# A change to a kernel

A Trainium2 kernel in Tile for eight cores. Each change is traced through the code before it is run; then its result is given, and at the end why.

## The inputs

From the reference program:

~~~python
kernel_name = 'mk_flamingo_gated_d1_seqx_r4_a84ed0'
~~~

The reference program's inputs, by name, type and shape, before any split over the cores:

~~~text
x: bfloat16 [1, 2048, 256]
ctx_768: bfloat16 [1, 1601, 192]
g_xattn: bfloat16 [1]
g_ffn: bfloat16 [1]
L0_xattn_Wq: bfloat16 [256, 256]
L0_xattn_bq: bfloat16 [256]
L0_xattn_Wk: bfloat16 [192, 256]
L0_xattn_bk: bfloat16 [256]
L0_xattn_Wv: bfloat16 [192, 256]
L0_xattn_bv: bfloat16 [256]
L0_xattn_W1: bfloat16 [256, 512]
L0_xattn_b1: bfloat16 [512]
L0_xattn_W2: bfloat16 [512, 256]
L0_xattn_b2: bfloat16 [256]
L0_ffn_Wg: bfloat16 [256, 16]
L0_ffn_bg: bfloat16 [16]
L0_ffn_w1: bfloat16 [16, 256, 256]
L0_ffn_b1: bfloat16 [16, 1]
L0_ffn_w2: bfloat16 [16, 256, 256]
L0_ffn_b2: bfloat16 [16, 1]
L0_ffn_w3: bfloat16 [16, 256, 256]
L0_ffn_b3: bfloat16 [16, 1]
~~~

## The kernel

This version passes the check below. Parts that the changes do not touch are left out, as marked.

~~~python
import concourse.tile as tile
from concourse import bass
from concourse import mybir
from concourse.libnrt import PhysicalAddress, get_dma_mask_from_physical, logical_to_physical_core_id
from concourse.kernels.custom_comms.mesh import tile_mesh_allgather_device
F32 = mybir.dt.float32
BF16 = mybir.dt.bfloat16
I32 = mybir.dt.int32
ALU = mybir.AluOpType
ACT = mybir.ActivationFunctionType
AX = mybir.AxisListType
GROUPS = [list(range(8))]
NTOK = 256
NKEY = 1601
KT = 13
NH = 16
NE = 16
CAP = 64
R = 24
C = 32
EPS = 1e-5
CHUNKS = ((0, 2), (2, 5))
LEAN = (0, 1, 2, 3, 4, 5, 33, 34, 37)
LIM2 = 240.0 ** 2
class CountingPE:
    def __init__(self, pe):
        self.pe, self.cols = pe, 0.0
    def matmul(self, out, lhsT, rhs, **kw):
        n = 1
        for d in rhs.shape[1:]:
            n *= d
        self.cols += n * lhsT.shape[0] / 128
        return self.pe.matmul(out, lhsT=lhsT, rhs=rhs, **kw)
    def transpose(self, out, in_, ident):
        self.cols += in_.shape[0] * in_.shape[0] / 128
        return self.pe.transpose(out, in_, ident)
def input_shard_spec():
    return {"x": (None, ("core_a", "core_b", "hbm"), None)}
def robust(tc, nc, ins, out, P, Q):
    V, S, G, T = nc.vector, nc.scalar, nc.gpsimd, nc.tensor
    C = 64
    with (
        tc.sbuf_pool(name="r_const", bufs=1) as cp,
        tc.sbuf_pool(name="r_work", bufs=1) as wp,
        tc.sbuf_pool(name="r_rot", bufs=3) as rp,
        tc.psum_pool(name="r_ps", bufs=2) as pp,
    ):
        x_sb = wp.tile([128, 2, 256], BF16, name="r_x_sb")
        nc.sync.dma_start(out=x_sb[:], in_=ins["x"][0].rearrange("(t p) d -> p t d", p=128))
        ctx_sb = wp.tile([128, KT, 192], BF16, name="r_ctx_sb")
        ctx = ins["ctx_768"][0]
        nc.scalar.dma_start(out=ctx_sb[:, 0:4, :], in_=ctx[0:512].rearrange("(k p) d -> p k d", p=128))
        wk_a = wp.tile([128, 256], BF16, name="r_wk_a")
        wk_b = wp.tile([64, 256], BF16, name="r_wk_b")
        wv_a = wp.tile([128, 256], BF16, name="r_wv_a")
        wv_b = wp.tile([65, 256], BF16, name="r_wv_b")
        wq = wp.tile([128, 2, 256], BF16, name="r_wq")
        nc.sync.dma_start(out=wk_a[:], in_=ins[P + "Wk"][0:128])
        nc.sync.dma_start(out=wk_b[:], in_=ins[P + "Wk"][128:192])
        nc.scalar.dma_start(out=wq[:], in_=ins[P + "Wq"].rearrange("(k p) d -> p k d", p=128))
        nc.sync.dma_start(out=ctx_sb[:, 4:12, :], in_=ctx[512:1536].rearrange("(k p) d -> p k d", p=128))
        nc.sync.dma_start(out=ctx_sb[0:65, 12, :], in_=ctx[1536:1601])
        nc.sync.dma_start(out=wv_a[:], in_=ins[P + "Wv"][0:128])
        nc.sync.dma_start(out=wv_b[0:64], in_=ins[P + "Wv"][128:192])
        nc.sync.dma_start(out=wv_b[64:65], in_=ins[P + "bv"].unsqueeze(0))
        bq_b = wp.tile([128, 2], BF16, name="r_bq_b")
        nc.sync.dma_start(out=bq_b[:], in_=ins[P + "bq"].rearrange("(k p) -> p k", p=128))
        gx_b = wp.tile([128, 2], BF16, name="r_gx_b")
        nc.sync.dma_start(out=gx_b[:, 0:1], in_=ins["g_xattn"].partition_broadcast(128))
        nc.sync.dma_start(out=gx_b[:, 1:2], in_=ins["g_ffn"].partition_broadcast(128))
        w1p = wp.tile([128, 4, 512], BF16, name="r_w1p")
        G.memset(w1p[:], 0.0)
        w1v = ins[P + "W1"].rearrange("(g h d) o -> h d g o", h=4, d=16)
        for h in range(4):
            nc.sync.dma_start(out=w1p[32 * h : 32 * h + 16], in_=w1v[h])
        b1c_b = wp.tile([128, 4], BF16, name="r_b1c_b")
        nc.sync.dma_start(out=b1c_b[:], in_=ins[P + "b1"].rearrange("(k p) -> p k", p=128))
        w2f = wp.tile([128, 4, 256], BF16, name="r_w2f")
        nc.sync.dma_start(out=w2f[:], in_=ins[P + "W2"].rearrange("(k p) d -> p k d", p=128))
        b2r = wp.tile([1, 256], BF16, name="r_b2r")
        nc.sync.dma_start(out=b2r[:], in_=ins[P + "b2"].unsqueeze(0))
        wg_b = wp.tile([128, 2, 16], BF16, name="r_wg_b")
        nc.sync.dma_start(out=wg_b[:], in_=ins[Q + "Wg"].rearrange("(k p) e -> p k e", p=128))
        bg_b = wp.tile([128, 1], BF16, name="r_bg_b")
        bgv = ins[Q + "bg"].unsqueeze(1)
        for s in range(8):
            nc.sync.dma_start(out=bg_b[16 * s : 16 * s + 16], in_=bgv)
        eb = wp.tile([1, 2, 16], BF16, name="r_eb")
        nc.sync.dma_start(out=eb[:, 0, :], in_=ins[Q + "b1"].rearrange("e o -> o e"))
        nc.sync.dma_start(out=eb[:, 1, :], in_=ins[Q + "b2"].rearrange("e o -> o e"))
        eb3 = wp.tile([128, 8], BF16, name="r_eb3")
        b3v = ins[Q + "b3"].rearrange("(i two) o -> two (i o)", two=2)
# ... lines 93 to 95 left out
        for n in ("w1", "w2", "w3"):
# ... lines 97 to 102 left out
            we.append(w)
        idf = cp.tile([128, 128], F32, name="r_idf")
        G.memset(idf[:], 0.0)
        G.affine_select(out=idf[:], in_=idf[:], compare_op=ALU.not_equal, fill=1.0, base=0,
                        pattern=[[-1, 128]], channel_multiplier=1)
        idb = cp.tile([128, 128], BF16, name="r_idb")
        V.tensor_copy(idb[:], idf[:])
        pi = cp.tile([128, 1], I32, name="r_pi")
        G.iota(pi[:], pattern=[[0, 1]], base=0, channel_multiplier=1)
        par_i = cp.tile([128, 2], I32, name="r_par_i")
        V.tensor_scalar(out=par_i[:, 1:2], in0=pi[:], scalar1=4, scalar2=1,
                        op0=ALU.logical_shift_right, op1=ALU.bitwise_and)
        par = cp.tile([128, 2], F32, name="r_par")
        V.tensor_copy(par[:, 1:2], par_i[:, 1:2])
        V.tensor_scalar(out=par[:, 0:1], in0=par[:, 1:2], scalar1=-1.0, scalar2=1.0, op0=ALU.mult, op1=ALU.add)
# ... lines 118 to 123 left out
        G.affine_select(out=smask[:], in_=smask[:], compare_op=ALU.is_ge, fill=0.0, base=0,
                        pattern=[[-16, 8], [0, 8]], channel_multiplier=1)
        G.affine_select(out=smask[:], in_=smask[:], compare_op=ALU.is_ge, fill=0.0, base=15,
                        pattern=[[16, 8], [0, 8]], channel_multiplier=-1)
        e16 = cp.tile([128, 16], F32, name="r_e16")
        V.tensor_reduce(out=e16[:], in_=idf[:].rearrange("p (s e) -> p e s", e=16), axis=AX.X, op=ALU.add)
        esum = cp.tile([128, 8, 16], BF16, name="r_esum")
        V.tensor_copy(esum[:], e16[:].unsqueeze(1).to_broadcast([128, 8, 16]))
        iot = cp.tile([128, 64], F32, name="r_iot")
        G.iota(iot[:], pattern=[[1, 64]], base=0, channel_multiplier=0, allow_small_or_imprecise_dtypes=True)
# ... lines 134 to 140 left out
        S.activation(tg[:], gx_b[:], ACT.Tanh)
# ... lines 142 to 150 left out
        V.tensor_copy(wg[:], wg_b[:].unsqueeze(2).to_broadcast([128, 2, 8, 16]))
        ebr = cp.tile([1, 2, 16, 64], BF16, name="r_ebr")
        V.tensor_copy(ebr[:], eb[:].unsqueeze(3).to_broadcast([1, 2, 16, 64]))
        def ln_stats(src, name):
# ... lines 155 to 160 left out
            S.activation(rs[:], mv[:, :, 1], ACT.Ln, bias=epsc[:])
            S.activation(rs[:], rs[:], ACT.Exp, scale=-0.5)
# ... lines 163 to 170 left out
        for d in range(2):
            for t in range(2):
                T.transpose(tp[:, d, t * 128 : t * 128 + 128], xn[:, t, d * 128 : d * 128 + 128], idb[:])
# ... lines 174 to 189 left out
        for c in range(4):
# ... lines 191 to 193 left out
            for k in range(k0, k1):
                kn = min(128, NKEY - k * 128)
                o = (k - k0) * 128
                T.transpose(tA[:, 0, o : o + kn], ctx_sb[0:kn, k, 0:128], idb[0:kn, 0:kn])
                T.transpose(tA[0:64, 1, o : o + kn], ctx_sb[0:kn, k, 128:192], idb[0:kn, 0:kn])
            V.tensor_copy(ctA[:, k0 * 128 : k0 * 128 + n], tA[:, 0, 0:n])
            S.copy(ctB[0:64, k0 * 128 : k0 * 128 + n], tA[0:64, 1, 0:n])
# ... lines 201 to 219 left out
        for t in range(2):
# ... lines 221 to 231 left out
            for h in range(NH):
                V.tensor_scalar(out=dg[:, t, h, :], in0=idb[:], scalar1=mxn[:, t, h : h + 1], scalar2=None, op0=ALU.mult)
# ... lines 234 to 241 left out
        def scores(us):
# ... lines 243 to 253 left out
            S.activation(pt[0:kn, 0 : len(us)], sc[0:kn, 0 : len(us)], ACT.Exp, scale=0.25)
# ... lines 255 to 300 left out
        xb = wp.tile([128, 2, 256], BF16, name="r_xb")
# ... lines 302 to 304 left out
        V.tensor_copy(xb[:], xf[:])
# ... lines 306 to 316 left out
        V.tensor_scalar(out=lg[:], in0=lp[:], scalar1=bgc[:], scalar2=None, op0=ALU.add)
# ... lines 318 to 327 left out
        V.tensor_scalar(out=nmx[:], in0=send[:, 0:1], scalar1=-1.0, scalar2=None, op0=ALU.mult)
        V.memset(send[:, 64:72], 0.0)
        junk = wp.tile([128, 256], F32, name="r_junk")
        S.activation(junk[:], lg[:], ACT.Exp, bias=nmx[:], accum_out=send[:, 64:65])
        recv = wp.tile([128, 8, 72], F32, name="r_recv")
        tile_mesh_allgather_device(tc, recv[:], send[:], "R p f -> S p R f", replica_groups=GROUPS)
        gm = wp.tile([128, 1], F32, name="r_gm")
        V.tensor_reduce(out=gm[:], in_=recv[:, :, 0], axis=AX.X, op=ALU.max)
        ngm = wp.tile([128, 1], F32, name="r_ngm")
        V.tensor_scalar(out=ngm[:], in0=gm[:], scalar1=-1.0, scalar2=None, op0=ALU.mult)
        w8 = wp.tile([128, 8], F32, name="r_w8")
        S.activation(w8[:], recv[:, :, 0], ACT.Exp, bias=ngm[:])
        V.tensor_tensor(out=w8[:], in0=w8[:], in1=recv[:, :, 64], op=ALU.mult)
        den = wp.tile([128, 1], F32, name="r_den")
        V.tensor_reduce(out=den[:], in_=w8[:], axis=AX.X, op=ALU.add)
        V.reciprocal(den[:], den[:])
        pr = wp.tile([128, 256], F32, name="r_pr")
        S.activation(pr[:], lg[:], ACT.Exp, bias=ngm[:])
        V.tensor_scalar(out=pr[:], in0=pr[:], scalar1=den[:], scalar2=None, op0=ALU.mult)
        own3 = wp.tile([128, 8, 8], F32, name="r_own3")
        V.tensor_tensor(out=own3[:], in0=send[:, 0:64].rearrange("p (s j) -> p s j", j=8), in1=smask[:], op=ALU.mult)
        own = wp.tile([128, 8], F32, name="r_own")
        V.tensor_reduce(out=own[:], in_=own3[:].rearrange("p s j -> p j s"), axis=AX.X, op=ALU.add)
# ... lines 351 to 357 left out
        V.tensor_scalar(out=selc[:], in0=cnt[:], scalar1=float(CAP), scalar2=0.0, op0=ALU.is_lt, op1=ALU.add,
                        accum_out=sel1[:])
# ... lines 360 to 364 left out
        V.tensor_scalar(out=nm1[:], in0=np_[:, 0:1], scalar1=-1.0, scalar2=None, op0=ALU.add)
        oh = wp.tile([128, 64], F32, name="r_oh")
        thr = wp.tile([128, 1], F32, name="r_thr")
        V.tensor_scalar(out=oh[:], in0=iot[:], scalar1=nm1[:], scalar2=None, op0=ALU.is_equal)
        V.tensor_tensor(out=oh[:], in0=oh[:], in1=send[:, 0:64], op=ALU.mult)
        V.tensor_reduce(out=thr[:], in_=oh[:], axis=AX.X, op=ALU.add)
        has = wp.tile([128, 1], F32, name="r_has")
        V.tensor_scalar(out=has[:], in0=nm1[:], scalar1=0.0, scalar2=None, op0=ALU.is_ge)
        msk = wp.tile([128, 256], F32, name="r_msk")
        V.tensor_scalar(out=msk[:], in0=lg[:], scalar1=thr[:], scalar2=has[:], op0=ALU.is_ge, op1=ALU.mult)
        cum = wp.tile([128, 256], F32, name="r_cum")
        V.tensor_tensor_scan(out=cum[:], data0=on256[:], data1=msk[:], initial=0.0, op0=ALU.mult, op1=ALU.add)
        slot = wp.tile([128, 256], F32, name="r_slot")
        V.tensor_tensor(out=slot[:], in0=cum[:], in1=msk[:], op=ALU.mult)
# ... lines 379 to 386 left out
        io1 = cp.tile([128, 64], F32, name="r_io1")
        V.tensor_scalar(out=io1[:], in0=iot[:], scalar1=1.0, scalar2=None, op0=ALU.add)
        Sb = wp.tile([128, 2, 16, 64], BF16, name="r_Sb")
        for t in range(2):
            V.tensor_tensor(out=Sb[:, t], in0=io1[:].unsqueeze(1).to_broadcast([128, 16, 64]),
                            in1=sp[:, 0, t, :].unsqueeze(2).to_broadcast([128, 16, 64]), op=ALU.is_equal)
        xs = wp.tile([128, 2, 1024], BF16, name="r_xs")
        h1 = wp.tile([128, 2, 1024], BF16, name="r_h1")
# ... lines 395 to 398 left out
        vps = pp.tile([128, 8, 2], F32, tag="r_sm", name="r_vps")
        for i in range(8):
            for t in range(2):
                T.matmul(vps[:, i, :], lhsT=Sb[:, t, 2 * i : 2 * i + 2, :].rearrange("p e s -> p (e s)"),
                         rhs=prb[:, t, 2 * i : 2 * i + 2], start=(t == 0), stop=(t == 1), skip_group_check=True)
        vt = wp.tile([128, 8], F32, name="r_vt")
        V.tensor_scalar(out=vt[:], in0=vps[:, :, 0], scalar1=low[:, 0:1], scalar2=None, op0=ALU.mult)
        V.scalar_tensor_tensor(out=vs[:], in0=vps[:, :, 1], scalar=low[:, 1:2], in1=vt[:], op0=ALU.mult, op1=ALU.add)
        for c in range(2):
            cs = slice(512 * c, 512 * c + 512)
            gp = pp.tile([128, 2, 512], F32, tag="r_big", name="r_gp")
            for d in range(2):
                for t in range(2):
                    T.matmul(gp[:, d, :], lhsT=xb[:, t, d * 128 : d * 128 + 128],
                             rhs=Sb[:, t, 8 * c : 8 * c + 8, :].rearrange("p e s -> p (e s)"),
                             start=(t == 0), stop=(t == 1))
            V.tensor_copy(xs[:, :, cs], gp[:])
            src = xs
            for l, dst in ((0, h1), (1, h2)):
# ... lines 418 to 428 left out
                S.activation(dst[:, :, cs], lp_[:], ACT.Relu)
# ... lines 430 to 436 left out
            for i in range(4):
                I = 4 * c + i
                V.tensor_scalar(out=yS[:, I, :], in0=y3[:, i, :], scalar1=b3c[:, I : I + 1], scalar2=vs[:, I : I + 1],
                                op0=ALU.add, op1=ALU.mult)
            stp = pp.tile([128, 4, 256], BF16, tag="r_sm", name="r_stp")
            for i in range(4):
                for t in range(2):
                    T.transpose(stp[:, i, t * 128 : t * 128 + 128],
                                Sb[:, t, 8 * c + 2 * i : 8 * c + 2 * i + 2, :].rearrange("p e s -> p (e s)"), idb[:])
            S.copy(ST[:, 4 * c : 4 * c + 4, :], stp[:])
# ... lines 447 to 455 left out
        tile_mesh_allgather_device(tc, every[:], res[:].rearrange("p t d -> p (t d)"), "R p f -> S p R f", replica_groups=GROUPS)
# ... lines 457 to 470 left out
def fast(tc, nc, ins, out, P, Q, flag):
    V, S, G, T = nc.vector, nc.scalar, nc.gpsimd, CountingPE(nc.tensor)
    S.preload_act_table_set("natural_log_exp_and_others")
# ... lines 474 to 479 left out
    ):
# ... lines 481 to 491 left out
        load_ctx(S, 0, 2)
        nc.sync.dma_start(out=wk[:], in_=ins[P + "Wk"].rearrange("(k p) d -> p k d", p=96))
        S.dma_start(out=wq[:], in_=ins[P + "Wq"].rearrange("(k p) d -> p k d", p=128))
        nc.sync.dma_start(out=bqr[0:1], in_=ins[P + "bq"].unsqueeze(0))
        nc.sync.dma_start(out=wv[:], in_=ins[P + "Wv"].rearrange("(k p) d -> p k d", p=96))
        load_ctx(nc.sync, 2, 4)
        nc.sync.dma_start(out=ctx_sb[0:65, 4, :], in_=ctx[1536:1601])
        idb = cp.tile([128, 128], BF16, name="idb")
        G.memset(idb[:], 0.0)
        G.affine_select(out=idb[:], in_=idb[:], compare_op=ALU.not_equal, fill=1.0, base=0,
                        pattern=[[-1, 128]], channel_multiplier=1)
        pid = G.partition_id()
        ctx_own = wp.tile([128, 192], BF16, name="ctx_own")
        G.dma_start(out=ctx_own[:], in_=ctx[bass.ds(pid * 128 + 512, 128)])
        pi = cp.tile([128, 1], I32, name="pi")
        G.iota(pi[:], pattern=[[0, 1]], base=0, channel_multiplier=1)
        onb = cp.tile([128, 512], BF16, name="onb")
        V.memset(onb[:], 1.0)
        epsc = cp.tile([128, 1], F32, name="epsc")
        V.memset(epsc[:], EPS)
        ctT = wp.tile([96, 2, KT * 128], BF16, name="ctT")
        vA = wp.tile([128, KT, NH, 17], BF16, name="vA")
        G.memset(vA[:, :, :, 16:17], 1.0)
        vS = wp.tile([128, 8, 2, 17], BF16, name="vS")
        G.memset(vS[:], 0.0)
        G.memset(vS[0:64, :, 0, 16:17], 1.0)
        G.memset(vS[64:128, :, 1, 16:17], 1.0)
        kvs = wp.tile([128, 256 + 272], BF16, name="kvs")
        kvr = wp.tile([128, 8, 256 + 272], BF16, name="kvr")
        G.memset(kvs[:, 256:528].rearrange("p (h d) -> p h d", d=17)[:, :, 16:17], 1.0)
        par_i = cp.tile([128, 2], I32, name="par_i")
        par = cp.tile([128, 2], F32, name="par")
        gx_b = wp.tile([128, 2], BF16, name="gx_b")
        nc.sync.dma_start(out=gx_b[:, 0:1], in_=ins["g_xattn"].partition_broadcast(128))
        nc.sync.dma_start(out=gx_b[:, 1:2], in_=ins["g_ffn"].partition_broadcast(128))
        w1f = wp.tile([128, 2, 512], BF16, name="w1f")
        nc.sync.dma_start(out=w1f[:], in_=ins[P + "W1"].rearrange("(k p) d -> p k d", p=128))
        bvc = wp.tile([128, 2], BF16, name="bvc")
        nc.sync.dma_start(out=bvc[:], in_=ins[P + "bv"].rearrange("(k p) -> p k", p=128))
        b1r = wp.tile([1, 512], BF16, name="b1r")
        nc.sync.dma_start(out=b1r[:], in_=ins[P + "b1"].unsqueeze(0))
        w2f = wp.tile([128, 4, 256], BF16, name="w2f")
        nc.sync.dma_start(out=w2f[:], in_=ins[P + "W2"].rearrange("(k p) d -> p k d", p=128))
        b2r = wp.tile([1, 256], BF16, name="b2r")
        nc.sync.dma_start(out=b2r[:], in_=ins[P + "b2"].unsqueeze(0))
        wg_b = wp.tile([128, 2, 16], BF16, name="wg_b")
        nc.sync.dma_start(out=wg_b[:], in_=ins[Q + "Wg"].rearrange("(k p) e -> p k e", p=128))
        eb = wp.tile([1, 2, 16], BF16, name="eb")
        nc.sync.dma_start(out=eb[:, 0, :], in_=ins[Q + "b1"].rearrange("e o -> o e"))
        nc.sync.dma_start(out=eb[:, 1, :], in_=ins[Q + "b2"].rearrange("e o -> o e"))
        eb3 = wp.tile([128, 16], BF16, name="eb3")
        nc.sync.dma_start(out=eb3[:], in_=ins[Q + "b3"].rearrange("e o -> (e o)").partition_broadcast(128))
        we = [wp.tile([128, NE, 2, 256], BF16, name="e" + n) for n in ("w1", "w2", "w3")]
        idf = cp.tile([128, 128], F32, name="idf")
        G.tensor_copy(idf[:], idb[:])
        tri = cp.tile([128, 128], BF16, name="tri")
        G.affine_select(out=tri[:], in_=onb[:, 0:128], compare_op=ALU.is_ge, fill=0.0, base=0,
                        pattern=[[1, 128]], channel_multiplier=-1)
        def blockmask(name, n, w):
            t = cp.tile([128, n], F32, name=name)
            G.memset(t[:], 1.0)
            G.affine_select(out=t[:], in_=t[:], compare_op=ALU.is_ge, fill=0.0, base=0,
                            pattern=[[-w, n]], channel_multiplier=1)
            G.affine_select(out=t[:], in_=t[:], compare_op=ALU.is_ge, fill=0.0, base=w - 1,
                            pattern=[[w, n]], channel_multiplier=-1)
            return t
        smask = blockmask("smask", 8, 16)
        vm = blockmask("vm", 4, 32)
        blk = cp.tile([128, 2, 16], BF16, name="blk")
        G.memset(blk[:], 0.0)
        for j in range(2):
# ... lines 563 to 570 stand in the diff
        esum = cp.tile([128, 16], BF16, name="esum")
        tg = cp.tile([128, 2], F32, name="tg")
        ge = cp.tile([128, 2], F32, name="ge")
        b1g = cp.tile([128, 512], BF16, name="b1g")
        b2g = cp.tile([128, 256], BF16, name="b2g")
        G.memset(b1g[:], 0.0)
        G.memset(b2g[:], 0.0)
        w2g = cp.tile([128, 4, 256], BF16, name="w2g")
        b3c = cp.tile([128, 4], F32, name="b3c")
        b3t = cp.tile([128, 4, 4], F32, name="b3t")
        ebr = cp.tile([128, 2, 2, 8, C], BF16, name="ebr")
        G.memset(ebr[:], 0.0)
        wg = cp.tile([128, 2, 16], F32, name="wg")
        wgc = cp.tile([128, 2, 16], F32, name="wgc")
        xnT = wp.tile([128, 2, 2, 128], BF16, name="xnT")
        qbd = wp.tile([128, 2, 2, 2, 128], BF16, name="qbd")
        qpad = wp.tile([128, 2, 2, 4, 2, 128], BF16, name="qpad")
        m4 = blockmask("m4", 4, 32)
        kT = wp.tile([128, 2, KT * 128], BF16, name="kT")
        x1 = wp.tile([128, 2, 256], F32, name="x1")
        xb = wp.tile([128, 2, 256], BF16, name="xb")
        lgr = wp.tile([128, 2, 8, 16], F32, name="lgr")
        lgt = lgr[:, :, 0, :]
        lg = wp.tile([128, 2, 24 + 128], F32, name="lg")
        recv = wp.tile([128, 8, 28], F32, name="recv")
        nmx = wp.tile([128, 1], F32, name="nmx")
        class LN:
            def __init__(self, name):
                self.st = wp.tile([128, 6], F32, name=name + "_st")
                self.mv = wp.tile([128, 2], F32, name=name + "_mv")
                self.rs = wp.tile([128, 1], F32, name=name + "_rs")
            def stats(self, src):
                V.bn_stats(out=self.st[:], in_=src)
                V.bn_aggr(out=self.mv[:], in_=self.st[:])
            def rstd(self):
                self.rstd_a()
                self.rstd_b()
            def rstd_a(self):
                S.activation(self.rs[:], self.mv[:, 1:2], ACT.Ln, bias=epsc[:])
            def rstd_b(self):
                S.activation(self.rs[:], self.rs[:], ACT.Exp, scale=-0.5)
            def apply(self, dst, src):
                V.tensor_scalar(out=dst, in0=src, scalar1=self.mv[:, 0:1], scalar2=self.rs[:],
                                op0=ALU.subtract, op1=ALU.mult)
        with tc.psum_pool(name="ps", bufs=2) as pp:
            early = [True, False]
            def sm(shape, dt, name):
                early[1] = early[0] and not early[1]
                return pp.tile(shape, dt, tag="acc" if early[1] else "sm", name=name, bufs=1)
            def big(shape, dt, name):
                return pp.tile(shape, dt, tag="sc", name=name, bufs=3)
            class QHalf:
                def __init__(self, t):
                    self.t = t
                    self.ln = LN(f"ln1{t}")
                    self.xn = wp.tile([128, 256], BF16, name=f"xn{t}")
                def stats(self):
                    self.ln.stats(x_sb[:, self.t, :])
                def apply(self):
                    self.ln.apply(self.xn[:], x_sb[:, self.t, :])
                def trans(self):
                    tp = sm([128, 2, 128], BF16, "tpq")
                    for d in range(2):
                        T.transpose(tp[:, d, :], self.xn[:, d * 128 : d * 128 + 128], idb[:])
                    V.tensor_copy(xnT[:, :, self.t, :], tp[:])
                def proj(self, j):
# ... lines 637 to 642 left out
                    V.tensor_tensor(out=qbd[:, t, j], in0=qp[:].unsqueeze(1).to_broadcast([128, 2, 128]),
                                    in1=par[:].unsqueeze(2).to_broadcast([128, 2, 128]), op=ALU.mult)
# ... lines 645 to 655 left out
            class KV:
# ... lines 657 to 660 left out
                def trans(self, part=None, act=False):
# ... lines 662 to 670 left out
                    for k in ks if part is None else ks[:half] if part == 0 else ks[half:]:
                        kn = min(128, NKEY - k * 128)
                        o = (k - self.k0) * 128
                        for d in range(2):
                            T.transpose(tA[:, d, o : o + kn], ctx_sb[0:kn, k, 96 * d : 96 * d + 96], idb[0:kn, 0:kn])
                    if part == 0:
                        return
                    if act:
                        S.copy(ctT[:, :, self.cs], tA[:, :, 0:n])
                    else:
                        V.tensor_copy(ctT[:, :, self.cs], tA[:, :, 0:n])
                def key(self, j, act=False, kp=None):
# ... lines 683 to 686 left out
                    if act:
                        S.copy(kT[:, j, self.cs], kp[:, 0 : self.n])
# ... lines 689 to 711 left out
            def last_kv():
                V.tensor_tensor(out=klast[:], in0=blk[:], in1=kT[:, :, 576:577].to_broadcast([128, 2, 16]), op=ALU.mult)
                vp = sm([16, 256], F32, "vpl")
                for d in range(2):
                    T.matmul(vp[:], lhsT=ctT[:, d, 576:577].to_broadcast([96, 16]), rhs=wv[:, d, :],
                             start=(d == 0), stop=(d == 1))
                V.tensor_tensor(out=vlast[:, :, 0:16], in0=vp[:].rearrange("p (h d) -> p h d", d=16),
                                in1=idf[0:16, 0:16].unsqueeze(2).to_broadcast([16, NH, 16]), op=ALU.mult)
                V.tensor_copy(vlast[:, :, 16], idf[0:16, 0:16])
            def last_scores():
# ... lines 722 to 727 left out
                S.activation(plast[:], sp[:], ACT.Exp, scale=0.25)
# ... lines 729 to 732 left out
            def own_trans():
                tA = sm([96, 2, 128], BF16, "tAo")
                for d in range(2):
                    T.transpose(tA[:, d, :], ctx_own[:, 96 * d : 96 * d + 96], idb[:])
# ... lines 737 to 752 left out
            def own_send():
                kvx["cm"] = tc.collective(replica_groups=GROUPS, shared_outs=[kvr[:]], sems=1)
                kvx["cc"] = cc = kvx["cm"].__enter__()
                cc.remote_dma_broadcast_einops(kvr[:], kvs[:], remote_sem=cc.sems[0], repeat="R p f -> S p R f")
# ... lines 757 to 782 left out
            def scores(n, hf, us):
                sc = big([128, 2, 4, 128], F32, "sc")
                for h in range(2):
                    for i, u in enumerate(us):
# ... lines 787 to 791 left out
                        if n in LEAN:
# ... lines 793 to 800 left out
                S.activation(pt[:], sc[:], ACT.Exp, scale=0.25)
                avq.append((hf, us, pt))
# ... lines 803 to 824 left out
            class Tail:
# ... lines 826 to 833 left out
                def norm(self):
                    acc = accs[self.t]
                    V.reciprocal(self.rcp[:], acc[:, :, 16:17])
                    V.tensor_tensor(out=self.at[:], in0=acc[:, :, 0:16], in1=self.rcp[:].to_broadcast([128, NH, 16]),
                                    op=ALU.mult)
                def trans(self):
                    ap_ = sm([128, 2, 128], BF16, "ap_")
                    for d in range(2):
                        T.transpose(ap_[:, d, :], self.at[:, 8 * d : 8 * d + 8, :].rearrange("p h d -> p (h d)"), idb[:])
                    V.tensor_copy(self.aT[:], ap_[:])
                def hidden(self, h, act, hp=None):
# ... lines 845 to 852 left out
                    if act:
                        S.activation(self.hT[:, 2 * h : 2 * h + 2, :], hp, ACT.Relu)
# ... lines 855 to 867 left out
                def out_tok_x(self):
                    T.matmul(self.yp[:], lhsT=idb[:], rhs=x_sb[:, self.t, :], start=True, stop=False,
                             skip_group_check=True)
                    T.matmul(self.yp[:], lhsT=onb[:, 0:128], rhs=b2g[:], start=False, stop=False, skip_group_check=True)
                def out_dim_x(self):
                    for d in range(2):
                        ds = slice(d * 128, d * 128 + 128)
                        T.matmul(self.yT[:, d, :], lhsT=x_sb[:, self.t, ds], rhs=idb[:], start=(d == 0), stop=False,
# ... lines 876 to 878 left out
                def out_dim(self, d, act):
# ... lines 880 to 888 left out
                    if d == 1:
                        if act:
                            S.copy(self.x1T[:], yT[:])
                        else:
                            V.tensor_copy(self.x1T[:], yT[:])
                def keep(self):
                    (S.copy if self.t == 1 else V.tensor_copy)(x1[:, self.t, :], self.yp[:])
                def logits(self):
# ... lines 897 to 899 left out
                    V.tensor_scalar(out=lgr[:, self.t], in0=lp[:].unsqueeze(1).to_broadcast([128, 8, 16]),
# ... lines 901 to 917 left out
                def lnx(self):
                    self.ln.apply(xb[:, self.t, :], x1[:, self.t, :])
            def gate_a():
                V.tensor_scalar(out=ge[:], in0=gx_b[:], scalar1=2.0, scalar2=80.0, op0=ALU.mult, op1=ALU.min)
            def gate_b():
                S.activation(ge[:], ge[:], ACT.Exp)
# ... lines 924 to 935 left out
            def setup_wg():
# ... lines 937 to 940 left out
                V.scalar_tensor_tensor(out=wgc[:], in0=wgm[:].unsqueeze(1).to_broadcast([128, 2, 16]),
                                       scalar=-1.0 / 256, in1=wg[:], op0=ALU.mult, op1=ALU.add)
            def setup_small():
                with nc.allow_low_precision("0 and 1"):
                    V.tensor_reduce(out=esum[:], in_=idb[:].rearrange("p (s e) -> p e s", e=16), axis=AX.X, op=ALU.add)
                V.tensor_tensor(out=b3t[:], in0=eb3[:].rearrange("p (i e) -> p i e", e=4),
                                in1=vm[:].unsqueeze(1).to_broadcast([128, 4, 4]), op=ALU.mult)
                V.tensor_reduce(out=b3c[:], in_=b3t[:], axis=AX.X, op=ALU.add)
                for h in range(2):
                    for l in range(2):
                        hh = h if l == 0 else 1 - h
                        V.tensor_copy(ebr[0:1, h, l], eb[:, l, 8 * hh : 8 * hh + 8].unsqueeze(2).to_broadcast([1, 8, C]))
# ... lines 953 to 1026 left out
                if hf == 0:
                    lag = 7 if n < 10 else 6 if n < 12 else 5 if n < 14 else 4 if n < 16 else 3
                else:
                    lag = 3 if local < 22 else 2 if local < 24 else 1
                if n == 7:
                    early[0] = False
                while len(avq) > lag:
                    av()
                for f in (bg0 if hf == 0 else bg1).get(local, ()):
                    f()
                want = max(want + 904 * 1.0, T.cols - 200)
                if T.cols < want:
                    if spare:
                        warm(spare.get(hf, spare[0]), want - T.cols, start=False)
            assert local >= max(bg1), local
            while avq:
                warm(spare[1], 960, start=False)
                av()
            wmt = big([128, 2, 512], F32, "wmt")
            yy = big([128, 2, 512], F32, "yy")
            zz = big([128, 2, 512], F32, "zz")
            t1.yp = yy[:, 0, 0:256]
            t1.norm()
            t1.out_tok_x()
            warm(wmt[:, 0, :], 768)
            t1.trans()
            t1.yT = pp.tile([128, 2, 128], F32, tag="acc", name="yT1", bufs=1)
            t1.out_dim_x()
            warm(wmt[:, 0, :], 256)
            t1.hidden(0, False)
            t1.hidden(1, True, zz[:, 1, 0:256])
            warm(wmt[:, 0, :], 128)
            t1.out_tok(0)
            t1.out_tok(1)
            t1.out_dim(0, True)
            t1.out_dim(1, True)
            t1.ln.rstd()
            warm(wmt[:, 0, :], 512)
            t1.logits()
            warm(wmt[:, 0, :], 512)
            t1.spread()
            warm(wmt[:, 0, :], 512 * 7)
            t1.sort(0)
            V.tensor_scalar(out=nmx[:], in0=send[:, 1:2], scalar1=-1.0, scalar2=None, op0=ALU.mult)
            junk = rp.tile([128, 2, 128], F32, name="junk")
            S.activation(junk[:], lg[:, :, 24:152], ACT.Exp, bias=nmx[:], accum_out=send[:, 25:26])
            t1.sort(1)
            t1.sort(2)
            own3 = wp.tile([128, 3, 8], F32, name="own3")
            own = wp.tile([128, 3], F32, name="own")
            with tc.collective(replica_groups=GROUPS, shared_outs=[recv[:]], sems=1) as cc:
                cc.remote_dma_broadcast_einops(recv[:], send[:], remote_sem=cc.sems[0], repeat="R p f -> S p R f")
                V.tensor_tensor(out=own3[:], in0=send[:, 1:25].rearrange("p (j s) -> p j s", s=8),
                                in1=smask[:].unsqueeze(1).to_broadcast([128, 3, 8]), op=ALU.mult)
                V.tensor_reduce(out=own[:], in_=own3[:], axis=AX.X, op=ALU.add)
                t1.keep()
                t1.lnx()
                cc.wait_inc(cc.sems[0], 16, acquire=[recv[:]])
        with tc.psum_pool(name="px", bufs=8, reuse_waits="tile") as px:
            def bank(shape, dt, name):
                return px.tile(shape, dt, tag="b", name=name)
            cnt = wp.tile([128, 3], F32, name="cnt")
            selc = wp.tile([128, 3], F32, name="selc")
            selb = wp.tile([128, 1], BF16, name="selb")
            oh = wp.tile([16, 25], F32, name="oh")
# ... lines 1092 to 1098 stand in the diff
            w8j = wp.tile([16, 8], F32, name="w8j")
            den = wp.tile([16, 1], F32, name="den")
            lden = wp.tile([16, 1], F32, name="lden")
            cc_ = wp.tile([16, 1], F32, name="cc_")
            pa = wp.tile([128, 2, 16], F32, name="pa")
            prb = wp.tile([128, 2, 16], BF16, name="prb")
            xs = wp.tile([128, 2, 512], BF16, name="xs")
            h1 = wp.tile([128, 2, 512], BF16, name="h1")
            h2 = wp.tile([128, 2, 512], BF16, name="h2")
            ST = wp.tile([128, 4, 256], BF16, name="ST")
            yS = wp.tile([128, 4, 256], BF16, name="yS")
            vt = wp.tile([128, 4, 4], F32, name="vt")
            vs = wp.tile([128, 4], F32, name="vs")
            b3v = wp.tile([128, 4], F32, name="b3v")
            l24s = wp.tile([128, 8], F32, name="l24s")
            l24 = wp.tile([128, 1], F32, name="l24")
            cnt4 = wp.tile([128, 1], F32, name="cnt4")
            fl1 = wp.tile([128, 1], F32, name="fl1")
            flm = wp.tile([128, 2], F32, name="flm")
            flb = wp.tile([128, 1], BF16, name="flb")
            res = [wp.tile([128, 256], BF16, name=f"res{t}") for t in range(2)]
            lps = {}
            def bias(h):
                for m in range(2):
                    b = bank([128, 2, 256], F32, "lps")
                    T.matmul(b[:], lhsT=onb[:, 0:128], rhs=ebr[:, h].rearrange("p l e s -> p l (e s)"),
                             start=True, stop=False, skip_group_check=True)
# ... lines 1126 to 1141 stand in the diff
                cs = slice(256 * h, 256 * h + 256)
                for m in range(2):
                    for e in range(8):
                        for k in range(2):
                            T.matmul(lps[l, h, m][:, C * e : C * e + C],
                                     lhsT=we[l][:, 8 * h + e, k, m * 128 : m * 128 + 128],
                                     rhs=src[:, k, 256 * h + C * e : 256 * h + C * e + C],
                                     start=False, stop=(k == 1), skip_group_check=True)
                    if m == 0:
                        S.activation(dst[:, m, cs], lps[l, h, m][:], ACT.Relu)
                    else:
                        V.tensor_scalar(out=dst[:, m, cs], in0=lps[l, h, m][:], scalar1=0.0, scalar2=None, op0=ALU.max)
            def back(h):
                stp = bank([128, 2, 256], BF16, "stp")
                for i in range(2):
# ... lines 1157 to 1163 stand in the diff
                    y3 = bank([128, 256], F32, "y3")
                    I = 2 * h + i
                    for k in range(2):
                        for e in range(4):
                            T.matmul(y3[32 * e : 32 * e + 32, :],
                                     lhsT=h2[:, k, 128 * I + C * e : 128 * I + C * e + C],
                                     rhs=we[2][:, 4 * I + e, k, :], start=(k == 0), stop=(k == 1),
                                     skip_group_check=True)
                    if i == 0:
                        V.tensor_scalar(out=yS[:, I, :], in0=y3[:], scalar1=b3c[:, I : I + 1],
                                        scalar2=vs[:, I : I + 1], op0=ALU.add, op1=ALU.mult)
                    else:
                        S.activation(yS[:, I, :], y3[:], ACT.Identity, scale=vs[:, I : I + 1], bias=b3v[:, I : I + 1])
            bias(0)
            bias(1)
            wmx = bank([128, 512], F32, "wmx")
            warm(wmx, 768)
            for j in range(3):
                cj = rp.tile([128, 8, 24], F32, name="cj")
                V.tensor_scalar(out=cj[:], in0=recv[:, :, 1:25], scalar1=own[:, j : j + 1], scalar2=0.0,
                                op0=ALU.is_gt, op1=ALU.add, accum_out=cnt[:, j : j + 1])
            V.tensor_scalar(out=selc[:], in0=cnt[:], scalar1=float(CAP), scalar2=0.0, op0=ALU.is_lt, op1=ALU.add,
                            accum_out=selb[:])
            np_ = bank([16, 1], F32, "np_")
            T.matmul(np_[:], lhsT=esum[:], rhs=selb[:], start=True, stop=True)
            warm(wmx, 512)
            V.tensor_reduce(out=gm[:], in_=recv[0:16, :, 1], axis=AX.X, op=ALU.max)
            V.tensor_scalar(out=ngm[:], in0=gm[:], scalar1=-1.0, scalar2=None, op0=ALU.mult)
            S.activation(w8[:], recv[0:16, :, 1], ACT.Exp, bias=ngm[:])
            V.scalar_tensor_tensor(out=oh[:], in0=iot[0:16], scalar=np_[:, 0:1], in1=send[0:16, 0:25],
                                   op0=ALU.is_equal, op1=ALU.mult, accum_out=thr[:])
            tb = bank([128, 16], F32, "tb")
            T.transpose(tb[:], thr[:].to_broadcast([16, 128]), idf[0:16, 0:16])
            warm(wmx, 512)
            V.tensor_tensor(out=mk[:], in0=lgt, in1=tb[:].unsqueeze(1).to_broadcast([128, 2, 16]), op=ALU.is_ge)
            rkp = bank([128, 2, 16], F32, "rkp")
            T.matmul(rkp[:], lhsT=tri[:], rhs=mk[:], start=True, stop=False, skip_group_check=True)
            T.matmul(rkp[:, 1, :], lhsT=onb[:, 0:128], rhs=mk[:, 0, :], start=False, stop=True, skip_group_check=True)
            warm(wmx, 512)
            V.tensor_tensor(out=w8j[:], in0=w8[:], in1=recv[0:16, :, 25], op=ALU.mult)
            V.tensor_reduce(out=den[:], in_=w8j[:], axis=AX.X, op=ALU.add)
            S.activation(lden[:], den[:], ACT.Ln)
            V.tensor_tensor(out=rk[:], in0=rkp[:], in1=mk[:], op=ALU.mult)
# ... lines 1207 to 1218 stand in the diff
            V.tensor_tensor(out=pa[:], in0=lgt, in1=cb[:].unsqueeze(1).to_broadcast([128, 2, 16]), op=ALU.add)
            S.activation(prb[:], pa[:], ACT.Exp)
            back(0)
            V.tensor_tensor(out=l24s[:], in0=recv[:, :, 24], in1=smask[:], op=ALU.mult)
            V.tensor_reduce(out=l24[:], in_=l24s[:], axis=AX.X, op=ALU.add)
            layer(0, 1, xs, h1)
# ... lines 1225 to 1231 stand in the diff
            V.tensor_tensor(out=b3v[:], in0=vs[:], in1=b3c[:], op=ALU.mult)
            layer(1, 0, h1, h2)
            back(1)
            cj = rp.tile([128, 8, 24], F32, name="cj")
            V.tensor_scalar(out=cj[:], in0=recv[:, :, 1:25], scalar1=l24[:], scalar2=0.0,
                            op0=ALU.is_gt, op1=ALU.add, accum_out=cnt4[:])
            V.tensor_reduce(out=flm[:], in_=recv[:, :, 26:28].rearrange("p r i -> p i r"), axis=AX.X, op=ALU.max)
            V.tensor_scalar(out=fl1[:], in0=flm[:, 0:1], scalar1=flm[:, 1:2], scalar2=LIM2, op0=ALU.mult, op1=ALU.is_le)
            V.tensor_scalar(out=fl1[:], in0=fl1[:], scalar1=-1.0, scalar2=1.0, op0=ALU.mult, op1=ALU.add)
            layer(1, 1, h1, h2)
            V.scalar_tensor_tensor(out=flb[:], in0=cnt4[:], scalar=float(CAP), in1=fl1[:], op0=ALU.is_lt, op1=ALU.add)
            last(0)
            flp = bank([1, 1], F32, "flp")
            T.matmul(flp[:], lhsT=flb[:], rhs=onb[:, 0:1], start=True, stop=True)
            last(1)
            for t in range(2):
                op = bank([128, 256], F32, "op")
                for i in range(4):
                    T.matmul(op[:], lhsT=ST[:, i, t * 128 : t * 128 + 128], rhs=yS[:, i, :],
                             start=(i == 0), stop=(i == 3), skip_group_check=True)
                V.scalar_tensor_tensor(out=res[t][:], in0=op[:], scalar=tg[:, 1:2], in1=x1[:, t, :],
                                       op0=ALU.mult, op1=ALU.add)
            ov = out[0].rearrange("(r t p) d -> p r t d", r=8, p=128)
            for t in range(2):
                nc.sync.dma_start(out=ov[:, 0, t, :], in_=res[t][:])
            V.tensor_scalar(out=flag[:], in0=flp[:], scalar1=0.0, scalar2=None, op0=ALU.is_gt)
            with tc.collective(replica_groups=GROUPS, shared_outs=[e[:] for e in every], sems=2) as cc:
                for arm in tc.SwitchCoreId([mybir.EngineType.Pool]):
                    r = arm.logical % 8
                    phys = [logical_to_physical_core_id(arm.logical - r + i, arm.node_id_4, trn_type="TRN2") for i in range(8)]
                    masks = [get_dma_mask_from_physical(p, phys[0]) for p in phys]
                    to = PhysicalAddress.from_phys(phys[0], node_id=arm.node_id_4)
                    if r == 0:
                        cc.wait_entry_barrier(synchronizes=[e[:] for e in every])
                        for t in range(2):
                            cc.wait_inc(cc.sems[t], sum(bin(m).count("1") for m in masks[1:]), acquire=[every[t][:]])
                    else:
                        for t in range(2):
                            cc.remote_dma(every[t][:, r - 1, :], res[t][:], remote_sem=cc.sems[t], pid=to.pnc,
                                          routing_id=to.rid, dma_engine_mask=masks[r])
            for t in range(2):
                nc.sync.dma_start(out=ov[:, 1:8, t, :], in_=every[t][:])
~~~

## The check

Each version is built for the chip and then run in the instruction-level simulator with its race detector on. The run must end, and the outputs must be finite and agree with the reference within bounds. A version can fail by a data race, a semaphore race, a deadlock, NaN or inf, wrong values, a read of memory that it has not written, or a refusal by the build. The simulator fills memory that was never written with NaN and refuses most reads of bytes that still belong to an earlier tile. Tile gives a tile its slot at its first write; tiles of one tag take their slots in the order in which the code first writes them, while other ready work may be reordered; a deadlock over slots is found when the kernel is built.

## Change 1, to the kernel above

~~~diff
--- before.py
+++ after.py
@@ -563,8 +563,8 @@
             G.tensor_copy(blk[:, j, 8 * j : 8 * j + 8], smask[:])
         iot = cp.tile([128, 25], F32, name="iot")
         G.iota(iot[:], pattern=[[1, 25]], base=0, channel_multiplier=0, allow_small_or_imprecise_dtypes=True)
-        io1 = cp.tile([128, C], BF16, name="io1")
-        G.iota(io1[:], pattern=[[1, C]], base=1, channel_multiplier=0, allow_small_or_imprecise_dtypes=True)
+        io1 = cp.tile([128, C, 8], BF16, name="io1")
+        G.iota(io1[:], pattern=[[1, C], [0, 8]], base=1, channel_multiplier=0, allow_small_or_imprecise_dtypes=True)
         send = wp.tile([128, 28], F32, name="send")
         G.memset(send[:], 0.0)
         G.memset(send[:, 0:1], 3.0e38)
@@ -1092,7 +1092,8 @@
             thr = wp.tile([16, 1], F32, name="thr")
             mk = wp.tile([128, 2, 16], BF16, name="mk")
             rk = wp.tile([128, 2, 16], BF16, name="rk")
-            Sb = wp.tile([128, 2, 16, C], BF16, name="Sb")
+            Ss = wp.tile([128, 2, 2, C, 8], BF16, name="Ss")
+            Sb = Ss[:].rearrange("p t h s e -> p t h e s")
             gm = wp.tile([16, 1], F32, name="gm")
             ngm = wp.tile([16, 1], F32, name="ngm")
             w8 = wp.tile([16, 8], F32, name="w8")
@@ -1126,16 +1127,16 @@
                     lps[0, h, m], lps[1, 1 - h, m] = b[:, 0, :], b[:, 1, :]
             def onehot(h):
                 for t in range(2):
-                    V.tensor_tensor(out=Sb[:, t, 8 * h : 8 * h + 8], in0=io1[:].unsqueeze(1).to_broadcast([128, 8, C]),
-                                    in1=rk[:, t, 8 * h : 8 * h + 8].unsqueeze(2).to_broadcast([128, 8, C]),
+                    V.tensor_tensor(out=Ss[:, t, h], in0=io1[:],
+                                    in1=rk[:, t, 8 * h : 8 * h + 8].unsqueeze(1).to_broadcast([128, C, 8]),
                                     op=ALU.is_equal)
             def gather(h):
                 gp = []
                 for d in range(2):
-                    gp.append(bank([128, 256], F32, "gp"))
+                    gp.append(bank([128, 8, C], F32, "gp")[:].rearrange("p e s -> p (e s)"))
                     for t in range(2):
-                        T.matmul(gp[d][:], lhsT=xb[:, t, d * 128 : d * 128 + 128],
-                                 rhs=Sb[:, t, 8 * h : 8 * h + 8, :].rearrange("p e s -> p (e s)"),
+                        T.matmul(gp[d].rearrange("p (e s) -> p e s", e=8), lhsT=xb[:, t, d * 128 : d * 128 + 128],
+                                 rhs=Sb[:, t, h],
                                  start=(t == 0), stop=(t == 1), skip_group_check=True)
                 return gp
             def layer(l, h, src, dst):
@@ -1157,7 +1158,7 @@
                     for t in range(2):
                         I = 2 * h + i
                         T.transpose(stp[:, i, t * 128 : t * 128 + 128],
-                                    Sb[:, t, 4 * I : 4 * I + 4, :].rearrange("p e s -> p (e s)"), idb[:])
+                                    Sb[:, t, h, 4 * i : 4 * i + 4, :], idb[:])
                 V.tensor_copy(ST[:, 2 * h : 2 * h + 2, :], stp[:])
             def last(h):
                 for i in range(2):
@@ -1207,12 +1208,12 @@
             onehot(0)
             onehot(1)
             gp = gather(0)
-            S.copy(xs[:, 0, 0:256], gp[0][:])
-            V.tensor_copy(xs[:, 1, 0:256], gp[1][:])
+            S.copy(xs[:, 0, 0:256], gp[0])
+            V.tensor_copy(xs[:, 1, 0:256], gp[1])
             V.tensor_tensor(out=cc_[:], in0=ngm[:], in1=lden[:], op=ALU.subtract)
             gp = gather(1)
-            S.copy(xs[:, 0, 256:512], gp[0][:])
-            V.tensor_copy(xs[:, 1, 256:512], gp[1][:])
+            S.copy(xs[:, 0, 256:512], gp[0])
+            V.tensor_copy(xs[:, 1, 256:512], gp[1])
             cb = bank([128, 16], F32, "cb")
             T.transpose(cb[:], cc_[:].to_broadcast([16, 128]), idf[0:16, 0:16])
             layer(0, 0, xs, h1)
@@ -1225,7 +1226,7 @@
             vps = bank([128, 4, 4], F32, "vps")
             for i in range(4):
                 for t in range(2):
-                    T.matmul(vps[:, i, :], lhsT=Sb[:, t, 4 * i : 4 * i + 4, :].rearrange("p e s -> p (e s)"),
+                    T.matmul(vps[:, i, :], lhsT=Sb[:, t, i // 2, 4 * (i % 2) : 4 * (i % 2) + 4, :],
                              rhs=prb[:, t, 4 * i : 4 * i + 4], start=(t == 0), stop=(t == 1), skip_group_check=True)
             V.tensor_tensor(out=vt[:], in0=vps[:], in1=vm[:].unsqueeze(1).to_broadcast([128, 4, 4]), op=ALU.mult)
             V.tensor_reduce(out=vs[:], in_=vt[:], axis=AX.X, op=ALU.add)
~~~

### Trace

1. Hunks in order.
- `io1` grows from `[128, C]` to `[128, C, 8]` BF16, and its iota pattern gains `[0, 8]`.
- `Sb` stops being a tile. `Ss` `[128, 2, 2, C, 8]` is the tile, and `Sb` is its view `p t h e s`.
- `onehot` writes `Ss[:, t, h]`, with `rk` broadcast along the middle dim, s, instead of along the last.
- `gather` allocates `[128, 8, C]` banks under tag "b", keeps a flattened view, and writes through a split view with `rhs=Sb[:, t, h]`.
- `back` feeds `Sb[:, t, h, 4 * i : 4 * i + 4, :]` to the transpose.
- The four evacuations drop `[:]` from `gp`.
- `vps` takes lhsT `Sb[:, t, i // 2, 4 * (i % 2) : ..., :]`.

2. The iota. Pattern `[[1, 32], [0, 8]]` with base 1 and multiplier 0 gives s+1 at (s, e), for 32 × 8 = 256 elements, matching the tile. The values 1 to 32 are exact in BF16. GpSimd writes SBUF, which is legal. The only printed reader of `io1` in `fast` is `onehot`. `robust` has its own F32 `io1`, which is untouched. Growth is 64 to 512 bytes per partition, 448 bytes more, and `Ss` has 2·2·32·8 = 1024 elements, equal to the old 2·16·32. The space question is small.

3. Are the bytes of `Ss` all written before a read, although `Sb` is formed before any write? The view only names addresses of `Ss`. `onehot(0)` writes (t=0, h=0) and (t=1, h=0), 256 elements each at offsets 0 and 512. `onehot(1)` writes offsets 256 and 768. That is 1024 of 1024. `gather(0)` is issued after both calls, and every read goes through the same tile, so the dependency tracker sees it. Closed by the order `onehot(0)`, `onehot(1)`, `gp = gather(0)`.

4. Is the comparison the same one? in0 is `io1[:]`, `[128, 32, 8]`. in1 is `rk[:, t, 8h:8h+8]`, `[128, 8]`, which `unsqueeze(1)` makes `[128, 1, 8]` and the broadcast makes `[128, 32, 8]` with steps 0 and 1. The output is `[128, 32, 8]`. Element (s, e) is rk[t, 8h+e] == s+1, as the old (e, s) element was. A masked token has rk = 0 and matches no s+1. Both inputs start at partition 0, so the Vector quadrant hazard in the Trainium skill's Vector page does not arise.

5. Does the view give experts in the old order? `rearrange("p t h s e -> p t h e s")` leaves (e, s) at e + 8s inside each half. The partition dim still comes first, as the SBUF page of the Trainium skill requires, and the later steps 1 and 8 stay within the partition's row of 1024 elements. The largest address in a half is 7 + 8·31 = 255, inside 256.

6. `gather`. The rhs is `[128, 8, 32]` with steps (1, 8), and the out view is `[128, 8, 32]` over one flat 256-column run, 1024 bytes F32, inside a 2 KiB bank. Column e·32+s gets Σ xb·[rk == s+1], the old layout.
- Trips: h=0, d=0, t=0 starts and t=1 stops; the last is h=1, d=1, t=1. The start and stop flags are unchanged, and each d has its own bank.
- `gp` entries are now APs, so `gp[0]` is the right operand for `S.copy(xs[:, 0, 0:256], gp[0])`: `[128, 256]` on both sides. All four uses dropped `[:]`.
- `CountingPE.matmul` multiplies rhs dims 8·32 = 256, the old count.

7. Do the rotating banks change? Tag "b" with `bufs=8` sees the same number of tiles in the same order. The tile's shape differs but not its bytes, and each tile pads to one bank. First writes are still in `gather` before `cb`. No slot cycle is added. The tile behind a `gp` view is released after its last accessor, which is the copy into `xs`.

8. `back`. For h=0, i=0 the old slice was experts 0 to 3; the new one is half 0, e 0 to 3. For h=1, i=1 the old I=3 was experts 12 to 15; the new one is half 1, e 4 to 7, i.e. 8+4. These agree. The operand is `[128, 4, 32]` with steps (1, 8), 128 columns, and the output slice is `[128, 128]`. Is a three-dim data operand taken for a transpose? `CountingPE.transpose` uses only `in_.shape[0]` = 128. In order, its columns are e·32+s, so output row e·32+s matches the old row. The ISA operand form in the SBUF page of the Trainium skill is a 4-D pattern of steps and counts, so two free dims can be encoded. The printed transposes all used flat operands earlier; whether the builder checks rank is not in the printed lines.

9. `vps`. For i=0: half 0, e 0 to 3. For i=1: half 0, e 4 to 7. For i=3: half 1, e 4 to 7 = experts 12 to 15, paired with `prb[:, t, 12:16]`. lhsT has 4·32 = 128 columns and the output is `vps[:, i, :]`, `[128, 4]`, so row e·32+s lines up with `vm`, whose blocks are 32 wide. The same rank question applies to lhsT. The tensor-engine page of the Trainium skill states fast weight load for 128 non-fp32 weights as four chunks of 32 columns, packed or strided; each expert here is one run of 32 at step 8, well inside the step range it gives, although the distance between chunks is 1 rather than 32 steps. That page does not say whether such a two-dim pattern is refused, so this remains the only open risk.

10. Ordering elsewhere. No semaphore, collective or wait is touched. `layer`, `last` and the final `op` matmuls read `xs`, `h2`, `ST` and `yS`, whose layouts are the old ones. `ebr` is still (e, s), matching the `gp` column order that `xs` keeps. Every printed use of `Sb` in `fast` has been converted.

11. Weighing. Indices, values, coverage and bank use all close. The riskiest new access is the two-dim strided stationary operand in `back` and `vps`; the count 4·32 = 128 against `[128, 128]` and `[128, 4]` outputs, together with the multi-dim operand encoding, closes it as far as the lines show. A refusal at build over that operand is the remaining possibility. The forecast is a pass.

Verdict before the run: it passes the check (chance of passing: 75 in 100).

### Result

The version was refused by the build.

~~~text
AssertionError: matmul: the stationary operand (lhsT) lowers to [[1024, 128], [1, 4], [8, 32]], which must be a [K, M] pattern with exactly one free dimension (got 3 dims including the partition dim); slice or rearrange lhsT so its free dims merge (the compiler back end: "RHS AP can only have one free dimension")
~~~

## Trying a fix

The message shows an lhsT with two free dims, [1, 4] and [8, 32], over `Ss`, whose row is 2·2·32·8 = 1024 elements. Four experts step by 1 and their 32 slots by 8. Merging with e outside needs an expert step of 8·32 = 256. The change set this off in `back` and `vps`, where the view `Sb` replaces flat 128-column slices. A transpose computes in.T @ identity, so its data is stationary too, and `back(0)` stands before `vps`. Steps 8, 9 and 11 raised the rank question but forecast a pass. A repair must supply one free dim while keeping row 32·e+s, which `yS` and `vm` need. One expert is [8, 32], so both places need per-expert products into partitions 32·e, as `last` does. Regrouping `Ss` by fours would merge only as s·4+e.

~~~diff
--- before.py
+++ after.py
@@ -1154,10 +1154,11 @@
                         V.tensor_scalar(out=dst[:, m, cs], in0=lps[l, h, m][:], scalar1=0.0, scalar2=None, op0=ALU.max)
             def back(h):
-                stp = bank([128, 2, 256], BF16, "stp")
+                stp = bank([128, 2, 256], F32, "stp")
                 for i in range(2):
                     for t in range(2):
-                        I = 2 * h + i
-                        T.transpose(stp[:, i, t * 128 : t * 128 + 128],
-                                    Sb[:, t, h, 4 * i : 4 * i + 4, :], idb[:])
+                        for e in range(4):
+                            T.matmul(stp[32 * e : 32 * e + 32, i, t * 128 : t * 128 + 128],
+                                     lhsT=Sb[:, t, h, 4 * i + e, :], rhs=idb[:], start=True, stop=True,
+                                     skip_group_check=True)
                 V.tensor_copy(ST[:, 2 * h : 2 * h + 2, :], stp[:])
             def last(h):
@@ -1226,7 +1227,9 @@
             vps = bank([128, 4, 4], F32, "vps")
             for i in range(4):
-                for t in range(2):
-                    T.matmul(vps[:, i, :], lhsT=Sb[:, t, i // 2, 4 * (i % 2) : 4 * (i % 2) + 4, :],
-                             rhs=prb[:, t, 4 * i : 4 * i + 4], start=(t == 0), stop=(t == 1), skip_group_check=True)
+                for e in range(4):
+                    for t in range(2):
+                        T.matmul(vps[32 * e : 32 * e + 32, i, :], lhsT=Sb[:, t, i // 2, 4 * (i % 2) + e, :],
+                                 rhs=prb[:, t, 4 * i : 4 * i + 4], start=(t == 0), stop=(t == 1),
+                                 skip_group_check=True)
             V.tensor_tensor(out=vt[:], in0=vps[:], in1=vm[:].unsqueeze(1).to_broadcast([128, 4, 4]), op=ALU.mult)
             V.tensor_reduce(out=vs[:], in_=vt[:], axis=AX.X, op=ALU.add)
~~~

Every stationary operand taken from `Sb` is now [128, 32] with one free step of 8. The products by `idb` copy 0 and 1 exactly. `stp` in F32 fills 2·256·4 = 2048 bytes, one bank. Each `start` clears bits only, in its own quadrant, and every two-trip `vps` sum finishes before the next begins there. Partition offsets up to 96 already occur in `last`. A second refusal hidden behind the first, or an unforeseen rule for these small products, remains the modest risk. Chance of passing: 88 in 100.

The patched version passed the check.

The run confirms that the patch cures the fault for the check; it was not run on a chip. `back` and `vps` were changed together, so whether the transpose alone would be refused is not shown. Nor are per-expert products the only repair, as the text before the run has it: copying the one-hots into a tile in (e, s) order would also give lhsT one free dim. `onehot` and the `Ss` layout stay. Given up are the four transposes per `back` call, now 16 matmuls into an F32 `stp`, and the eight `vps` matmuls, now 32 of 32 columns each.

## Why change 1 failed

The deciding rule comes from the message: a stationary operand must lower to one free dimension. Two free dims meet it only when the outer step equals the inner step times the inner count. Before the change, `Sb` was `[128, 2, 16, C]`, so experts stepped by 32 over runs of 32 slots. Each slice that `back` and `vps` flattened by `"p e s -> p (e s)"` was one run of 128 columns.

On a chip. The build refuses this version, so no program exists and nothing reaches a chip.

The trace in hindsight. Step 8 asked the deciding question, "Is a three-dim data operand taken for a transpose?", and pointed to the 4-D operand encoding. That is a general operand form. It does not show that the stationary operand may keep two free dims. Step 9 raised the same doubt for lhsT, even noting that "the distance between chunks is 1 rather than 32 steps", yet left it open. Step 11 then called it closed "as far as the lines show" by a column count of 128 and that same encoding. The count says nothing about how many free dims the pattern keeps. The step did keep a refusal at build as the remaining possibility, and that is what happened.

Before the run, the printed code gave the sign: the `Sb` data operands in `back` and `vps` were flattened, and the change dropped the flattening where the element steps 1 and 8 cannot merge. The rhs in `gather` lost its flattening too, but it is the moving operand, and the patched version passed with it unchanged.

The layout arithmetic of steps 3, 5 and 6 holds, and the patched version still rests on it.

To carry over. When a change permutes the layout of a tile that serves as lhsT, or as the data of a PE transpose, write out the operand's steps and counts and check that the free dims merge into one: outer step equal to inner step times inner count. A correct column count does not show this.
